# Modulated transformer block with decayed attention and a routed mixture of experts

A Trainium2 kernel in raw Bass, and a series of changes to it. Each change is traced through the code, then its result is given.

The kernel takes 2048 tokens in four chunks of 512 and runs normalization, modulation, 16-head attention with a decay factor, a residual, a router and gated expert layers. PE does the products and transposes, ACT the affine steps and exponentials, DVE the score reductions, splits and routing arithmetic, Pool part of the normalization and the negated differences, and the sync queue DMAs. The eight PSUM banks are shared out as `ps_s` (four banks of scores), `ps_t` (two for turned scores), `ps_o` (attention output) and `ps_m` (most of the rest), and the prologue and the expert layers borrow several of them. Each engine has its own instruction stream, and only counted semaphores order accesses between engines. Within a chunk, 32 head steps run in eight quads, with the score, turn, exponential and value stages of successive quads overlapped.

## The inputs

The reference program's inputs, by name, type and shape:

~~~text
L0_attn_x: float32 [8, 256, 128]
L0_attn_Wq: float32 [128, 128]
L0_attn_bq: float32 [128]
L0_attn_Wk: float32 [128, 128]
L0_attn_bk: float32 [128]
L0_attn_Wv: float32 [128, 128]
L0_attn_bv: float32 [128]
L0_attn_Wo: float32 [128, 128]
L0_attn_bo: float32 [128]
L0_attn_alpha: float32 []
L0_ffn_Wr: float32 [128, 16]
L0_ffn_Wg: float32 [16, 128, 64]
L0_ffn_Wu: float32 [16, 128, 64]
L0_ffn_Wd: float32 [16, 64, 128]
L0_ffn_Sg: float32 [128, 128]
L0_ffn_Su: float32 [128, 128]
L0_ffn_Sd: float32 [128, 128]
L0_c: float32 [8, 128]
L0_wmod: float32 [128, 768]
~~~

## The kernel

This version passes the check below. Parts that the changes do not touch are left out, as marked.

~~~python
from contextlib import ExitStack
import numpy as np
import concourse.bass as bass
from concourse import mybir
F32 = mybir.dt.float32
F32R = mybir.dt.float32r
BF16 = mybir.dt.bfloat16
ALU = mybir.AluOpType
ACT = mybir.ActivationFunctionType
AX_X = mybir.AxisListType.X
P = 128
NB, SEQ, D = 8, 256, 128
HEADS, HD = 16, 8
E, FE, FS = 16, 64, 128
EPS = 1e-5
CHUNK = 512
NCHUNK = NB * SEQ // CHUNK
TT = CHUNK // P
BPC = CHUNK // SEQ
QUAD = 4
NG = HEADS // QUAD
STEPS = BPC * HEADS
QUADS = STEPS // QUAD
SLOTS = 4
VW, VD = 32, 9
NU = E * FE // P + FS // P
ROUTED = NU - 1
STACK = SLOTS * 16
PAIR = QUAD // 2
RING = 2 * QUAD
SB = QUAD
FR = 3
GU = 4
LAG_D = 3
NEG = -3.0e38
HUGE = 3.0e38
Q_HI, Q_LO, K_LO, K_HI = range(4)
SLOT_BLOCKS = ((Q_HI, K_HI), (Q_HI, K_LO), (Q_LO, K_HI), (Q_LO, K_LO))
SPLITS = ((), (0,), (1,), (2, 3), (4,), (5, 6), (7, 8), ())
W_Q, W_K, W_V, W_O = range(4)
B_Q, B_K, B_V, B_O = range(4)
SA, CA1, SB_, CB1, GA, GB = range(6)
GA_IN, SB_IN, CB_IN, GB_IN = range(2, 6)
def build(nc, x, c_t, w_first, v_first, w_attn, vecs, alpha, w_r, w_gu, w_d, w_mod, lag, ident, out):
    x_v = x.rearrange("(n p) d -> p n d", p=P)
    out_v = out.rearrange("(n p) d -> p n d", p=P)
    cw_dram = nc.dram_tensor("cw_dram", [NCHUNK, E, CHUNK], F32)
    with ExitStack() as ctx:
        def sb(name, shape, dt=F32):
            return ctx.enter_context(nc.sbuf_tensor(name, shape, dt))
        def sem(name):
            return ctx.enter_context(nc.semaphore(name))
# ... lines 53 to 94 left out
        struck = sb("struck", [P, TT, E + 8])
        ex, rz, zs = sb("ex", [P, TT, E]), sb("rz", [P, TT]), sb("zs", [P, TT])
        cw = sb("cw", [P, TT, E])
        cw_t = sb("cw_t", [E, CHUNK])
        cwb = sb("cwb", [P, ROUTED, CHUNK])
        gate_u = sb("gate_u", [P, 2, CHUNK])
        act = sb("act", [P, FR, CHUNK])
        act_hi = sb("act_hi", [P, FR, CHUNK], F32R)
        act_lo = sb("act_lo", [P, FR, CHUNK], F32R)
        y_t = res_t
        bank = [ctx.enter_context(nc.psum_tensor(f"bank{i}", [P, CHUNK], F32)) for i in range(8)]
        ps_s, ps_t, ps_o, ps_m = bank[0:SB], bank[SB:SB + 2], bank[6], bank[7]
        ps_first = (*ps_t, ps_m, ps_o)
        ps_gu, ps_y, ps_x = bank[0:GU], bank[GU:GU + 2], bank[6]
        s = {n: sem(n) for n in (
            "ld_x0 ld_x0b ld_x ld_mod ld_mod_b ld_first ld_attn ld_decay ld_ffn nalpha_ok decay_raw decay_ok silu_ok modt_mm modt_ok modb_mm modb_ok "
            "xn_a lnt_a h_a warm_ok first_mm first_hi first_ok bo_mm bo_ok gate_a gate_b gate_c gate_ok gabo_ok vone_ok pool_init lg_init whi_ok wlo_ok "
            "stats_ok mv_ok vare_ok rstd_ok nmean_ok nmr_ok xn_ok lnt_done h_ok qk_mm qk_hi_ok qk_lo_ok v_mm v_ok "
            "s_done ttr_done nd_done t_done exp_done pv_done ot_ok c_done rs_ok norm_ok "
            "at_done at_ok wo_done rt_ok rx_done x2_ok stats2_ok mv2_ok vare2_ok rstd2_ok nmean2_ok nmr2_ok xn2_ok ln2t_done "
            "h2t_ok h2hi_ok h2lo_ok r_done lg_ok top_ok fill_ok ls_ok struck_ok ex_ok zs_ok rz_ok em_ok "
            "cw_ok cwt_done cwt_ok cw_out "
            "gate_done up_done silu_done mul_done act_ok ahi_ok alo_ok down_done yt_ok yx_done "
            "y_added").split()}
        s_st = [sem(f"stacked{g}") for g in range(NG)]
        s_cwb = [sem(f"cwb_in{u}") for u in range(ROUTED)]
        s_out = sem("out_written")
        block = ctx.enter_context(nc.Block())
        def of_chunk(ap, c):
            return ap[:, c, :]
        def xs_of(c):
            return x_all[:, c * TT:c * TT + TT, :]
        def stack_slot(eng, g, slot):
            bq, bk = SLOT_BLOCKS[slot]
            eng.dma_start(qk_st[slot:P:SLOTS, :, g, :].bitcast(F32),
                          qk[32 * g:32 * g + 32, bq:bk + 1:bk - bq, :].bitcast(F32)).then_inc(s_st[g], 16)
        def seq_cols(b):
            return slice(b * SEQ, b * SEQ + SEQ)
        @block.sync
        def _(sp):
# ... lines 135 to 148 left out
            def stack(c, g):
                if c:
                    if g == 0:
                        sp.wait_ge(s["qk_lo_ok"], c * 2 + 2)
                    sp.wait_ge(s["s_done"], (c - 1) * STEPS + 8 * g + 8)
                    for slot in range(SLOTS):
# ... lines 155 to 161 left out
            def weights_out(c):
                sp.wait_ge(s["cwt_ok"], c + 1)
                sp.dma_start(cw_dram[c], cw_t[:]).then_inc(s["cw_out"], 16)
            def weights_in(c, u):
                if c:
                    sp.wait_ge(s["mul_done"], (c - 1) * ROUTED + u + 1)
                for k in range(2):
                    e = 2 * u + k
                    sp.dma_start(cwb[k * FE:k * FE + FE, u, :],
                                 cw_dram[c, e:e + 1, :].to_broadcast([FE, CHUNK])).then_inc(s_cwb[u], 16)
# ... lines 172 to 196 left out
        def _(pool):
            nc.gpsimd.memset(nhalf[:], -0.5).then_inc(s["pool_init"], 1)
            nc.gpsimd.memset(lg[:], NEG).then_inc(s["lg_init"], 1)
            def rstd_of(c, mv_, var_, rstd_, nmean_, ready, mid, done, neg, shifted):
                pool.wait_ge(s[ready], c + 1)
                nc.gpsimd.tensor_scalar(var_[:], mv_[:, :, 1], 1.0, EPS, ALU.mult, ALU.add).then_inc(s[mid], 1)
                if c:
                    pool.wait_ge(s[shifted], c)
                nc.gpsimd.tensor_scalar(nmean_[:], mv_[:, :, 0], -1.0, None, ALU.mult).then_inc(s[neg], 1)
                pool.wait_ge(s[mid], c + 1)
                nc.gpsimd.tensor_tensor(rstd_[:], var_[:], nhalf[:], ALU.pow).then_inc(s[done], 1)
            def shift_of(c, nmean_, rstd_, nmr_, ready, mid, done):
                pool.wait_ge(s[ready], c + 1)
                pool.wait_ge(s[mid], c + 1)
                nc.gpsimd.tensor_tensor(nmr_[:], nmean_[:], rstd_[:], ALU.mult).then_inc(s[done], 1)
            def ln1(c):
                rstd_of(c, mv, var_e, rstd, nmean, "mv_ok", "vare_ok", "rstd_ok", "nmean_ok", "nmr_ok")
                shift_of(c, nmean, rstd, nmr, "rstd_ok", "nmean_ok", "nmr_ok")
            def ln2(c):
                ln2_root(c)
                ln2_shift(c)
            def ln2_root(c):
                rstd_of(c, mv2, var_e2, rstd2, nmean2, "mv2_ok", "vare2_ok", "rstd2_ok", "nmean2_ok", "nmr2_ok")
            def ln2_shift(c):
                shift_of(c, nmean2, rstd2, nmr2, "rstd2_ok", "nmean2_ok", "nmr2_ok")
            def negdiff(i, q):
                for n in range(QUAD * q, QUAD * q + QUAD):
                    pool.wait_ge(s["ttr_done"], i * STEPS + n + 1)
                    for t in range(BPC):
                        last = nc.gpsimd.tensor_scalar(sc[:, n % RING, t, :], sc[:, n % RING, t, :], -1.0,
                                                       mx[:, n % RING, t:t + 1], ALU.mult, ALU.add)
                    last.then_inc(s["nd_done"], 1)
            def chunk(i):
                for q in range(QUADS):
                    negdiff(i, q)
                    if q == 0 and i < NCHUNK - 1:
                        ln1(i + 1)
                    if q == (4 if i == NCHUNK - 1 else 6) and i:
                        ln2(i - 1)
# ... lines 236 to 254 left out
        def _(act_e):
            def affine(dst, src, at, scale, bias):
                return nc.scalar.activation(dst, src, ACT.Identity, bias=bias[:, at:at + 1],
                                            scale=scale[:, at:at + 1])
            def h1(c):
                act_e.wait_ge(s["lnt_done"], c + 1)
                for b in range(BPC):
                    last = affine(h_t[:, seq_cols(b)], ps_m[:, seq_cols(b)], c * BPC + b,
                                  mod_t[:, CA1, :], mod_t[:, SA, :])
                last.then_inc(s["h_ok"], 1)
            def xn_of(c, rstd_, nmr_, dst, ready, done, tiles=range(TT)):
                act_e.wait_ge(s[ready], c + 1)
                for t in tiles:
                    last = nc.scalar.activation(dst[:, t, :], x_all[:, c * TT + t, :], ACT.Identity,
                                                bias=nmr_[:, t:t + 1], scale=rstd_[:, t:t + 1])
                if tiles[-1] == TT - 1:
                    last.then_inc(s[done], 1)
            def qk_hi_of(c, i, ps):
                act_e.wait_ge(s["qk_mm"], c * 2 + i + 1)
                if c and i == 0:
                    act_e.wait_ge(s_st[NG - 1], c * STACK)
                nc.scalar.activation(qk[:, (Q_HI, K_HI)[i], :], ps[:], ACT.Identity,
                                     bias=vec_sb[:, (B_Q, B_K)[i]:(B_Q, B_K)[i] + 1],
                                     scale=1.0).then_inc(s["qk_hi_ok"], 1)
            def v_take(c, ps):
                act_e.wait_ge(s["v_mm"], c + 1)
                if c > 1:
                    act_e.wait_ge(s["pv_done"], (c - 1) * QUADS)
                cells = v_one[:, c % 2, 0:TT * HEADS * VW].rearrange("p (a w) -> p a w", w=VW)
                nc.scalar.activation(cells[:, :, VD:VD + HD], ps[:].rearrange("p (a d) -> p a d", d=HD),
                                     ACT.Copy).then_inc(s["v_ok"], 1)
            def out_t(c, k):
                act_e.wait_ge(s["pv_done"], c * QUADS + 4 * k + 4)
                if 2 * c + k >= 2:
                    act_e.wait_ge(s["c_done"], 2 * c + k - 1)
                nc.scalar.activation(o_t[:, k, :], ps_o[:], ACT.Copy).then_inc(s["ot_ok"], 1)
            def exps(i, q, half):
                for n in range(QUAD * q + PAIR * half, QUAD * q + PAIR * half + PAIR):
                    act_e.wait_ge(s["t_done"], i * STEPS + n + 1)
                    if n % QUAD == 0 and (i or n >= RING):
                        act_e.wait_ge(s["pv_done"], i * QUADS + n // QUAD - 1)
                    nc.scalar.activation(pr[:, n % RING, :, :].rearrange("p a b -> p (a b)"), ps_t[n % 2][:],
                                         ACT.Exp, scale=-1.0).then_inc(s["exp_done"], 1)
            def attn_take(c):
                act_e.wait_ge(s["at_done"], c + 1)
                nc.scalar.activation(attn_t[:], ps_m[:], ACT.Copy).then_inc(s["at_ok"], 1)
            def gated(c):
                act_e.wait_ge(s["wo_done"], c + 1)
                for b in range(BPC):
                    last = affine(res_t[:, seq_cols(b)], ps_m[:, seq_cols(b)], c * BPC + b, mod_t[:, GA, :], ga_bo)
                last.then_inc(s["rt_ok"], 1)
# ... lines 306 to 313 left out
            def router_exp(c):
                act_e.wait_ge(s["ls_ok"], c + 1)
                nc.scalar.activation(ex[:], ex[:], ACT.Exp).then_inc(s["ex_ok"], 1)
            def weights_take(c):
                act_e.wait_ge(s["cwt_done"], c + 1)
                if c:
                    act_e.wait_ge(s["cw_out"], 16 * c)
                nc.scalar.activation(cw_t[:], ps_m[0:E, :], ACT.Copy).then_inc(s["cwt_ok"], 1)
            def split(k):
                if k == 0:
                    act_e.wait_ge(s["ld_ffn"], 48)
                nc.scalar.activation(wgu_hi[:, k, :, :], wgu_sb[:, k, :, :], ACT.Copy)
                nc.scalar.activation(wd_hi[:, k, :], wd_sb[:, k, :], ACT.Copy).then_inc(s["whi_ok"], 1)
            def early(i, q):
                last = i == NCHUNK - 1
                if q == 3 and i:
                    (gated if last else attn_take)(i - 1)
                if q == 5 and not last:
                    qk_hi_of(i + 1, 1, ps_m)
# ... lines 333 to 354 left out
            def chunk(i):
                prev, nxt = i > 0, i < NCHUNK - 1
                for q in range(QUADS):
                    early(i, q)
                    if q:
                        exps(i, q - 1, 0)
                    elif prev:
                        exps(i - 1, QUADS - 1, 0)
                    late(i, q)
                    if q:
                        exps(i, q - 1, 1)
                    elif prev:
                        exps(i - 1, QUADS - 1, 1)
                    if q == (7 if nxt else 5) and prev:
                        xn_of(i - 1, rstd2, nmr2, xn2, "nmr2_ok", "xn2_ok")
                    if q == 1 and nxt:
                        xn_of(i + 1, rstd, nmr, xn, "nmr_ok", "xn_ok")
                    if q == 3 and i > 1:
                        router_exp(i - 2)
                    if not prev:
                        for k in SPLITS[q]:
                            split(k)
            act_e.wait_ge(s["ld_mod"], 32)
            nc.scalar.activation(silu_c[:], ct_sb[:], ACT.Silu).then_inc(s["silu_ok"], 1)
            act_e.wait_ge(s["pool_init"], 1)
            nc.scalar.activation(spare[:], nhalf[:], ACT.Exp)
            def first_hi(b):
                for k in range(2):
                    act_e.wait_ge(s["first_mm"], 2 * b + k + 1)
                    nc.scalar.activation(act_hi[:, k, seq_cols(b)], ps_first[2 * b + k][:, 0:SEQ], ACT.Identity,
                                         bias=vf_sb[:, k, 2:3], scale=vf_sb[:, k, 1:2]).then_inc(s["first_hi"], 1)
            act_e.wait_ge(s["modt_ok"], 2)
            for b, (ready, done) in enumerate((("lnt_a", "h_a"), ("lnt_done", "h_ok"))):
                act_e.wait_ge(s[ready], 1)
                affine(h_t[:, seq_cols(b)], ps_first[2 + b][:, 0:SEQ], b, mod_t[:, CA1, :],
                       mod_t[:, SA, :]).then_inc(s[done], 1)
            first_hi(0)
            act_e.wait_ge(s["ld_decay"], 32)
            act_e.wait_ge(s["nalpha_ok"], 1)
            nc.scalar.activation(decay[:], decay[:], ACT.Exp, scale=nalpha[:, 0:1]).then_inc(s["decay_raw"], 1)
            first_hi(1)
            qk_hi_of(0, 0, ps_t[0])
            qk_hi_of(0, 1, ps_t[1])
            act_e.wait_ge(s["vone_ok"], 2)
            v_take(0, ps_m)
            act_e.wait_ge(s["gabo_ok"], 1)
            for i in range(NCHUNK):
                chunk(i)
            exps(NCHUNK - 1, QUADS - 1, 0)
            exps(NCHUNK - 1, QUADS - 1, 1)
            router_exp(NCHUNK - 2)
            def upper(i, u):
                act_e.wait_ge(s["act_ok"], i * NU + u + 1)
                if i or u >= FR:
                    act_e.wait_ge(s["down_done"], i * NU + u + 1 - FR)
                nc.scalar.activation(act_hi[:, u % FR, :], act[:, u % FR, :], ACT.Copy).then_inc(s["ahi_ok"], 1)
            def y_gated(c):
                act_e.wait_ge(s["down_done"], c * NU + NU)
                for b in range(BPC):
                    at = c * BPC + b
                    last = nc.scalar.activation(y_t[:, seq_cols(b)], ps_y[c % 2][:, seq_cols(b)], ACT.Identity,
                                                scale=mod_t[:, GB, at:at + 1])
                last.then_inc(s["yt_ok"], 1)
# ... lines 418 to 457 left out
        def _(dve):
            def ln_stats(c, st, sem_st):
                for t in range(TT):
                    last = nc.vector.bn_stats(st[:, t, :], x_all[:, c * TT + t, :])
                last.then_inc(s[sem_st], 1)
            def ln_mean(c, st, mv_, sem_st, sem_mv):
                dve.wait_ge(s[sem_st], c + 1)
                for t in range(TT):
                    last = nc.vector.bn_aggr(mv_[:, t, :], st[:, t, :])
                last.then_inc(s[sem_mv], 1)
            def ln_apply0():
                dve.wait_ge(s["rstd_ok"], 1)
                for t in range(TT):
                    last = nc.vector.tensor_scalar(xn[:, t, :], x_all[:, t, :], mv[:, t, 0:1], rstd[:, t:t + 1],
                                                   ALU.subtract, ALU.mult)
                    if t == BPC - 1:
                        last.then_inc(s["xn_a"], 1)
                last.then_inc(s["xn_ok"], 1)
            def qk_lo_of(c, i, ps):
                dve.wait_ge(s["qk_hi_ok"], c * 2 + i + 1)
                bias = vec_sb[:, (B_Q, B_K)[i]:(B_Q, B_K)[i] + 1]
                nc.vector.scalar_tensor_tensor(qk[:, (Q_LO, K_LO)[i], :], ps[:], bias,
                                               qk[:, (Q_HI, K_HI)[i], :].bitcast(F32), ALU.add,
                                               ALU.subtract).then_inc(s["qk_lo_ok"], 1)
            def norm(c, k):
                heads = ps_m[:].rearrange("p (a w) -> p a w", w=VW)[:, :, 0:2 * VD].rearrange(
                    "p a (l w) -> p a l w", l=2)
                dve.wait_ge(s["c_done"], 2 * c + k + 1)
                nc.vector.reciprocal(rsum[:], heads[:, :, :, HD]).then_inc(s["rs_ok"], 1)
                dve.wait_ge(s["rs_ok"], 2 * c + k + 1)
                if c and k == 0:
                    dve.wait_ge(s["at_done"], c)
                nc.vector.tensor_tensor(attn[:, :, 2 * k:2 * k + 2, :], heads[:, :, :, 0:HD],
                                        rsum[:].unsqueeze(3).to_broadcast([P, TT * QUAD, 2, HD]),
                                        ALU.mult).then_inc(s["norm_ok"], 1)
            def residual(c):
                dve.wait_ge(s["rx_done"], c + 1)
                nc.vector.tensor_tensor(xs_of(c), xs_of(c), ps_m[:].rearrange("p (t d) -> p t d", t=TT),
                                        ALU.add).then_inc(s["x2_ok"], 1)
                dve.wait_ge(s["x2_ok"], c + 1)
            def h2_lo_of(c):
                dve.wait_ge(s["h2hi_ok"], c + 1)
                nc.vector.tensor_tensor(of_chunk(h2_lo, c), h2_t[:], of_chunk(h2_hi, c).bitcast(F32),
                                        ALU.subtract).then_inc(s["h2lo_ok"], 1)
            def r_take(c):
                dve.wait_ge(s["r_done"], c + 1)
                nc.vector.tensor_copy(lg[:, :, 0:E],
                                      ps_m[:, 0:TT * E].rearrange("p (t e) -> p t e", t=TT)).then_inc(s["lg_ok"], 1)
            def r_top(c):
                dve.wait_ge(s["lg_ok"], c + 1)
                for t in range(TT):
                    last = nc.vector.max(top8[:, t, :], lg[:, t, 0:E])
                last.then_inc(s["top_ok"], 1)
            def r_shift(c):
                dve.wait_ge(s["top_ok"], c + 1)
                nc.vector.tensor_tensor(ex[:], lg[:, :, 0:E], top8[:, :, 0:1].to_broadcast([P, TT, E]),
                                        ALU.subtract).then_inc(s["ls_ok"], 1)
            def r_fill(c):
                dve.wait_ge(s["top_ok"], c + 1)
                nc.vector.memset(top8[:, :, 2:8], NEG).then_inc(s["fill_ok"], 1)
            def r_strike(c):
                dve.wait_ge(s["fill_ok"], c + 1)
                for t in range(TT):
                    last = nc.vector.match_replace(struck[:, t, :], top8[:, t, :], lg[:, t, :], HUGE)
                last.then_inc(s["struck_ok"], 1)
            def r_sum(c):
                dve.wait_ge(s["ex_ok"], c + 1)
                nc.vector.tensor_reduce(zs[:], ex[:], AX_X, ALU.add).then_inc(s["zs_ok"], 1)
            def r_inverse(c):
                dve.wait_ge(s["zs_ok"], c + 1)
                nc.vector.reciprocal(rz[:], zs[:]).then_inc(s["rz_ok"], 1)
            def r_keep(c):
                dve.wait_ge(s["struck_ok"], c + 1)
                nc.vector.scalar_tensor_tensor(cw[:], struck[:, :, 0:E], HUGE, ex[:], ALU.is_ge,
                                               ALU.mult).then_inc(s["em_ok"], 1)
            def r_weight(c):
                dve.wait_ge(s["em_ok"], c + 1)
                dve.wait_ge(s["rz_ok"], c + 1)
                nc.vector.tensor_tensor(cw[:], cw[:], rz[:].unsqueeze(2).to_broadcast([P, TT, E]),
                                        ALU.mult).then_inc(s["cw_ok"], 1)
            def head(i, n):
                dve.wait_ge(s["s_done"], i * STEPS + n + 1)
                if i or n >= RING:
                    dve.wait_ge(s["t_done"], i * STEPS + n - RING + 1)
                for t in range(BPC):
                    last = nc.vector.tensor_tensor_reduce(
                        sc[:, n % RING, t, :], ps_s[n % SB][:, t * SEQ:t * SEQ + SEQ], decay[:, t, :],
                        1.0, NEG, ALU.mult, ALU.max, mx[:, n % RING, t:t + 1])
                last.then_inc(s["ttr_done"], 1)
            def route_a(c):
                r_take(c)
                r_top(c)
            def route_b(c):
                r_shift(c)
                r_fill(c)
                r_strike(c)
            def route_c(c):
                r_sum(c)
                r_inverse(c)
                r_keep(c)
                r_weight(c)
            def split(k):
                dve.wait_ge(s["whi_ok"], k + 1)
                nc.vector.tensor_tensor(wgu_lo[:, k, :, :], wgu_sb[:, k, :, :],
                                        wgu_hi[:, k, :, :].bitcast(F32), ALU.subtract)
                nc.vector.tensor_tensor(wd_lo[:, k, :], wd_sb[:, k, :], wd_hi[:, k, :].bitcast(F32),
                                        ALU.subtract).then_inc(s["wlo_ok"], 1)
            def early(i, q):
                if q == 2 and i:
                    norm(i - 1, 1)
                if q == 4 and i < NCHUNK - 1:
                    qk_lo_of(i + 1, 0, ps_m)
                if q == (4 if i == NCHUNK - 1 else 6) and i:
                    residual(i - 1)
                if q == (6 if i == NCHUNK - 1 else 7):
                    norm(i, 0)
# ... lines 574 to 595 left out
                    if q == (4 if nxt else 3):
                        route_c(i - 2)
            def chunk(i):
                for q in range(1 if i == 0 else 0, QUADS):
                    head(i, QUAD * q)
                    early(i, q)
                    for n in range(QUAD * q + 1, QUAD * q + QUAD):
                        head(i, n)
                    late(i, q)
                    if i == 0:
                        for k in SPLITS[q - 1]:
                            split(k)
            nc.vector.memset(attn_t[:, 0:P], 0.0).then_inc(s["warm_ok"], 1)
            for t in range(TT):
                if t % BPC == 0:
                    dve.wait_ge(s["ld_x0b" if t else "ld_x0"], 16)
                last = nc.vector.bn_stats(stats[:, t, :], x_all[:, t, :])
            last.then_inc(s["stats_ok"], 1)
            ln_mean(0, stats, mv, "stats_ok", "mv_ok")
            dve.wait_ge(s["modt_mm"], 1)
            nc.vector.tensor_copy(mod_t[:, SA, :], ps_s[0][:, 0:NB]).then_inc(s["modt_ok"], 1)
            nc.vector.tensor_scalar(mod_t[:, CA1, :], ps_s[0][:, NB:2 * NB], 1.0, None, ALU.add).then_inc(s["modt_ok"], 1)
            ln_apply0()
            dve.wait_ge(s["modb_mm"], 1)
            nc.vector.tensor_copy(mod_t[:, SB_, :], ps_s[1][:, 0:NB]).then_inc(s["modb_ok"], 1)
            nc.vector.tensor_scalar(mod_t[:, CB1, :], ps_s[1][:, NB:2 * NB], 1.0, None, ALU.add).then_inc(s["modb_ok"], 1)
            gate = mod_t[:, GA:GB + 1, :]
            nc.vector.tensor_copy(gate, ps_s[1][:, 2 * NB:4 * NB].rearrange("p (m b) -> p m b", m=2)).then_inc(s["gate_a"], 1)
            dve.wait_ge(s["ld_decay"], 32)
            nc.vector.tensor_scalar(nalpha[:], alpha_sb[:], -1.0, None, ALU.mult).then_inc(s["nalpha_ok"], 1)
            def first_lo(b, k):
                dve.wait_ge(s["first_hi"], 2 * b + k + 1)
                nc.vector.scalar_tensor_tensor(qk_st[:, k, 0, seq_cols(b)], ps_first[2 * b + k][:, 0:SEQ], vf_sb[:, k, 0:1],
                                               act_hi[:, k, seq_cols(b)].bitcast(F32), ALU.add,
                                               ALU.subtract).then_inc(s["first_ok"], 1)
            first_lo(0, 0)
            first_lo(0, 1)
            dve.wait_ge(s["decay_raw"], 1)
            nc.vector.tensor_scalar(decay[:], decay[:], float(HD) ** -0.5, None, ALU.mult).then_inc(s["decay_ok"], 1)
            dve.wait_ge(s["lg_init"], 1)
            dve.wait_ge(s["decay_ok"], 1)
            head(0, 0)
            first_lo(1, 0)
            first_lo(1, 1)
            head(0, 1)
            qk_lo_of(0, 0, ps_t[0])
            head(0, 2)
            qk_lo_of(0, 1, ps_t[1])
            dve.wait_ge(s["bo_mm"], 1)
            nc.vector.tensor_tensor(bo2[:], ps_o[:, 0:1], vec_sb[:, B_O:B_O + 1], ALU.add).then_inc(s["bo_ok"], 1)
            head(0, 3)
            dve.wait_ge(s["gate_a"], 1)
            nc.vector.tensor_scalar(gate_s[:], gate, 0.0, 2.0, ALU.is_ge, ALU.mult).then_inc(s["gate_b"], 1)
            dve.wait_ge(s["gate_b"], 1)
            nc.vector.tensor_scalar(gate_s[:], gate_s[:], -1.0, None, ALU.add).then_inc(s["gate_b"], 1)
            dve.wait_ge(s["gate_b"], 2)
            nc.vector.tensor_tensor(gate_m[:], gate, gate_s[:], ALU.mult).then_inc(s["gate_c"], 1)
            dve.wait_ge(s["gate_c"], 1)
            nc.vector.scalar_tensor_tensor(gate, gate_m[:], 0.25, gate_s[:], ALU.max, ALU.mult).then_inc(s["gate_ok"], 1)
            dve.wait_ge(s["bo_ok"], 1)
            dve.wait_ge(s["gate_ok"], 1)
            nc.vector.tensor_scalar(ga_bo[:], mod_t[:, GA, :], bo2[:, 0:1], None, ALU.mult).then_inc(s["gabo_ok"], 1)
            late(0, 0)
            for i in range(NCHUNK):
                chunk(i)
            def y_add(c):
                dve.wait_ge(s["yx_done"], c + 1)
                nc.vector.tensor_tensor(xs_of(c), xs_of(c), ps_x[:].rearrange("p (t d) -> p t d", t=TT),
                                        ALU.add).then_inc(s["y_added"], 1)
            c = NCHUNK - 1
            for i in range(NCHUNK):
                for u in range(NU):
# ... lines 668 to 670 left out
                    if u < ROUTED:
                        dve.wait_ge(s_cwb[u], 32 * (i + 1))
                        nc.vector.tensor_tensor(gate_u[:, n % 2, :], up[:], cwb[:, u, :],
                                                ALU.mult).then_inc(s["mul_done"], 1)
                        dve.wait_ge(s["mul_done"], i * ROUTED + u + 1)
                    dve.wait_ge(s["silu_done"], n + 1)
                    if n >= FR:
                        dve.wait_ge(s["alo_ok"], n + 1 - FR)
                    nc.vector.tensor_tensor(act[:, r, :], gate_u[:, n % 2, :], (gate if u < ROUTED else up)[:],
                                            ALU.mult).then_inc(s["act_ok"], 1)
                    if i and u == 5:
                        y_add(i - 1)
# ... lines 683 to 703 left out
        def _(pe):
            def mm(o, l, r, start=True, stop=True, check=True, transpose=False):
                return nc.tensor.matmul(o, l, r, start=start, stop=stop, skip_group_check=not check,
                                        is_transpose=transpose or None)
            def transpose4(dst, src):
                for t in range(TT):
                    last = mm(dst[:, t * P:t * P + P], src[:, t, :], id_f[:], transpose=True)
                return last
            def tiles(ap):
                return ap[:].rearrange("p (t k) -> p t k", t=TT)
            def lnt(c):
                pe.wait_ge(s["xn_ok"], c + 1)
                transpose4(ps_m, xn).then_inc(s["lnt_done"], 1)
            def project(c, i, ps):
                pe.wait_ge(s["h_ok"], c + 1)
                mm(ps[:], wa_sb[:, (W_Q, W_K)[i], :], h_t[:]).then_inc(s["qk_mm"], 1)
            def project_v(c, ps):
                pe.wait_ge(s["h_ok"], c + 1)
                for t in range(TT):
                    last = mm(ps[:, t * P:t * P + P], h_t[:, t * P:t * P + P], wa_sb[:, W_V, :])
                last.then_inc(s["v_mm"], 1)
            def scores(i, q):
                g, b = q // BPC, q % BPC
                if i == 0 and g == 0:
                    pe.wait_ge(s["first_ok"], 2 * b + 2)
                elif b == 0:
                    pe.wait_ge(s_st[g], (i if g == 0 else i + 1) * STACK)
                if i or q:
                    pe.wait_ge(s["ttr_done"], i * STEPS + QUAD * q)
                for t in range(BPC):
                    for j in range(QUAD):
                        rows, q0 = slice(32 * j, 32 * j + 32), b * SEQ + t * P
                        last = mm(ps_s[j][:, t * SEQ:t * SEQ + SEQ], qk_st[rows, 0, g, q0:q0 + P],
                                  qk_st[rows, 1, g, b * SEQ:b * SEQ + SEQ])
                        if t == BPC - 1:
                            last.then_inc(s["s_done"], 1)
            def turn(i, q, half):
                for n in range(QUAD * q + PAIR * half, QUAD * q + PAIR * half + PAIR):
                    pe.wait_ge(s["nd_done"], i * STEPS + n + 1)
                    if i or n >= 2:
                        pe.wait_ge(s["exp_done"], i * STEPS + n - 1)
                    for kt in range(BPC):
                        for qt in range(BPC):
                            at = kt * SEQ + qt * P
                            last = mm(ps_t[n % 2][:, at:at + P], sc[:, n % RING, qt, kt * P:kt * P + P], id_f[:],
                                      transpose=True)
                    last.then_inc(s["t_done"], 1)
            def values(i, q):
                g, b = q // BPC, q % BPC
                pe.wait_ge(s["exp_done"], i * STEPS + QUAD * q + QUAD)
                if q == 0:
                    pe.wait_ge(s["v_ok"], i + 1)
                    pe.wait_ge(s["bo_ok"], 1)
                if q % 4 == 0 and (i or q):
                    pe.wait_ge(s["ot_ok"], 2 * i + q // 4)
                for kt in range(BPC):
                    for j in range(QUAD):
                        cell = (((b * BPC + kt) * NG + g) * QUAD + j) * VW + VD * (1 - g % 2)
                        last = mm(ps_o[VW * j:VW * j + VW, b * SEQ:b * SEQ + SEQ],
                                  v_one[:, i % 2, cell:cell + VW], pr[:, (QUAD * q + j) % RING, kt, :],
                                  start=q % 4 == 0 and kt == 0, stop=q % 4 == 3 and kt == BPC - 1, check=False)
                last.then_inc(s["pv_done"], 1)
            def by_token(c, k):
                pe.wait_ge(s["ot_ok"], 2 * c + k + 1)
                transpose4(ps_m, o_t[:, k, :].rearrange("p (t k) -> p t k", t=TT)).then_inc(s["c_done"], 1)
            def attn_turn(c):
                pe.wait_ge(s["norm_ok"], 2 * c + 2)
                transpose4(ps_m, attn[:].rearrange("p (t j) g d -> p t (j g d)", t=TT)).then_inc(s["at_done"], 1)
            def project_o(c):
                pe.wait_ge(s["at_ok"], c + 1)
                mm(ps_m[:], wa_sb[:, W_O, :], attn_t[:]).then_inc(s["wo_done"], 1)
            def res_turn(c):
                pe.wait_ge(s["rt_ok"], c + 1)
                transpose4(ps_m, tiles(res_t)).then_inc(s["rx_done"], 1)
            def ln2t(c):
                pe.wait_ge(s["xn2_ok"], c + 1)
                transpose4(ps_m, xn2).then_inc(s["ln2t_done"], 1)
            def router(c):
                pe.wait_ge(s["h2t_ok"], c + 1)
                pe.wait_ge(s["h2hi_ok"], c + 1)
                for t in range(TT):
                    last = mm(ps_m[:, t * E:t * E + E], h2_t[:, t * P:t * P + P], wr_sb[:])
                last.then_inc(s["r_done"], 1)
            def weights_turn(c):
                pe.wait_ge(s["cw_ok"], c + 1)
                for t in range(TT):
                    last = mm(ps_m[0:E, t * P:t * P + P], cw[:, t, :], id_f[:], transpose=True)
                last.then_inc(s["cwt_done"], 1)
            def early(i, q):
                nxt = i < NCHUNK - 1
                if q == 2 and i:
                    if i > 1:
                        pe.wait_ge(s["lg_ok"], i - 1)
                    else:
                        pe.wait_ge(s["norm_ok"], 1)
                    by_token(i - 1, 1)
                if q == 3 and i:
                    if nxt:
                        pe.wait_ge(s["h_ok"], i + 2)
                        attn_turn(i - 1)
                    else:
                        project_o(i - 1)
                if q == 5 and nxt:
                    if i:
                        pe.wait_ge(s["rt_ok"], i)
                    else:
                        pe.wait_ge(s["qk_lo_ok"], 3)
                    project(i + 1, 1, ps_m)
                if q == 6 and i:
                    if nxt:
                        pe.wait_ge(s["qk_lo_ok"], 2 * i + 4)
                        res_turn(i - 1)
                    else:
                        pe.wait_ge(s["cwt_ok"], i - 1)
                        by_token(i, 0)
                if q == 7 and nxt:
                    pe.wait_ge(s["v_ok"], i + 2)
                    by_token(i, 0)
            def late(i, q):
# ... lines 823 to 831 left out
                if q == 2 and nxt:
                    if i:
                        pe.wait_ge(s["norm_ok"], 2 * i)
                    else:
                        pe.wait_ge(s["qk_lo_ok"], 2)
                    lnt(i + 1)
                if q == 3 and nxt:
# ... lines 839 to 854 left out
                if q == 4 and i and nxt:
                    pe.wait_ge(s["qk_lo_ok"], 2 * i + 3)
                    project_o(i - 1)
                if q == 6 and nxt:
                    if i:
                        pe.wait_ge(s["x2_ok"], i)
                    else:
                        pe.wait_ge(s["qk_lo_ok"], 4)
                    project_v(i + 1, ps_m)
                if q == 7 and i > 1 and nxt:
                    pe.wait_ge(s["norm_ok"], 2 * i + 1)
                    weights_turn(i - 2)
            def chunk(i):
                for q in range(QUADS):
                    if i == 0 and q == 1:
                        pe.wait_ge(s["qk_lo_ok"], 2)
                        turn(0, 0, 0)
                    if i or q:
                        scores(i, q)
                    early(i, q)
                    if q:
                        if i or q > 1:
                            turn(i, q - 1, 0)
                    elif i:
                        turn(i - 1, QUADS - 1, 0)
                    if q > 1:
                        values(i, q - 2)
                    elif i:
                        values(i - 1, QUADS - 2 + q)
                    late(i, q)
                    if q:
                        turn(i, q - 1, 1)
                    elif i:
                        turn(i - 1, QUADS - 1, 1)
            pe.wait_ge(s["warm_ok"], 1)
            for k in range(10):
                mm(ps_o[:, 0:P], attn_t[:, 0:P], attn_t[:, 0:P])
            pe.wait_ge(s["ld_mod"], 32)
            pe.wait_ge(s["silu_ok"], 1)
            for k, m in enumerate((SA, CA1)):
                last = mm(ps_s[0][:, k * NB:k * NB + NB], wmod_sb[:, m, :], silu_c[:])
            last.then_inc(s["modt_mm"], 1)
            pe.wait_ge(s["ld_mod_b"], 16)
            for k, m in enumerate((SB_IN, CB_IN, GA_IN, GB_IN)):
                last = mm(ps_s[1][:, k * NB:k * NB + NB], wmod_sb[:, m, :], silu_c[:])
            last.then_inc(s["modb_mm"], 1)
            pe.wait_ge(s["ld_first"], 48)
            for b, (ready, done) in enumerate((("xn_a", "lnt_a"), ("xn_ok", "lnt_done"))):
                pe.wait_ge(s[ready], 1)
                for t in range(BPC * b, BPC * b + BPC):
                    last = mm(ps_first[2 + b][:, t % BPC * P:t % BPC * P + P], xn[:, t, :], id_f[:], transpose=True)
                last.then_inc(s[done], 1)
            def first(b, k):
                mm(ps_first[2 * b + k][:, 0:SEQ], wf_sb[:, k, :], h_t[:, seq_cols(b)]).then_inc(s["first_mm"], 1)
            pe.wait_ge(s["h_a"], 1)
            first(0, 0)
            first(0, 1)
            pe.wait_ge(s["h_ok"], 1)
            first(1, 0)
            pe.wait_ge(s["modt_ok"], 2)
            pe.wait_ge(s["gate_a"], 1)
            scores(0, 0)
            first(1, 1)
            pe.wait_ge(s["ld_attn"], 32)
            project(0, 0, ps_t[0])
            project(0, 1, ps_t[1])
            pe.wait_ge(s["first_ok"], 4)
            mm(ps_o[:, 0:1], wa_sb[:, W_O, :], vec_sb[:, B_V:B_V + 1]).then_inc(s["bo_mm"], 1)
            project_v(0, ps_m)
            for i in range(NCHUNK):
                chunk(i)
            turn(NCHUNK - 1, QUADS - 1, 0)
            values(NCHUNK - 1, QUADS - 2)
            turn(NCHUNK - 1, QUADS - 1, 1)
            pe.wait_ge(s["wlo_ok"], NU)
            def part(i, u, half, done):
                dst, hi, lo = ps_gu[(2 * (i * NU + u) + half) % GU], of_chunk(h2_hi, i), of_chunk(h2_lo, i)
                mm(dst[:], wgu_hi[:, u, half, :], hi, stop=False)
                mm(dst[:], wgu_lo[:, u, half, :], hi, start=False, stop=False)
                mm(dst[:], wgu_hi[:, u, half, :], lo, start=False).then_inc(s[done], 1)
            def down(i, u):
                pe.wait_ge(s["alo_ok"], i * NU + u + 1)
# ... lines 937 to 940 left out
                mm(ps_y[i % 2][:], wd_lo[:, u, :], hi, start=False, stop=False, check=False)
                mm(ps_y[i % 2][:], wd_hi[:, u, :], lo, start=False, stop=u == NU - 1, check=False).then_inc(s["down_done"], 1)
            def y_turn(c):
                pe.wait_ge(s["yt_ok"], c + 1)
                if c:
                    pe.wait_ge(s["y_added"], c)
                transpose4(ps_x, tiles(y_t)).then_inc(s["yx_done"], 1)
# ... lines 948 to 990 left out
_OUT = ("out_0_dram", (NB * SEQ, D))
def kernel(**inputs):
# ... lines 993 to 996 left out
    def by_unit(w, shared):
        w = w.reshape(E // 2, 2, D, FE).transpose(2, 0, 1, 3).reshape(D, E // 2, P)
        return np.concatenate([w, shared.reshape(D, 1, P)], axis=1)
    w_gu = np.stack([by_unit(a["Wg"], a["Sg"]), by_unit(a["Wu"], a["Su"])], axis=2)
    w_d = np.concatenate([a["Wd"].reshape(E // 2, P, D), a["Sd"].reshape(1, P, D)]).transpose(1, 0, 2)
    def by_slot(w):
        return w.reshape(NG, QUAD, HD, *w.shape[1:]).swapaxes(0, 1).reshape(w.shape)
# ... lines 1004 to 1023 left out
    args = [nc.dram_tensor(k, v.shape, mybir.dt.from_np(v.dtype), kind="ExternalInput").ap()
            for k, v in arrays.items()]
    args.append(nc.dram_tensor(_OUT[0], _OUT[1], F32, kind="ExternalOutput").ap())
# ... lines 1027 to 1030 left out
~~~

## The check

Each version is built for the chip and then run in the instruction-level simulator with its race detector on. The run must end, and the outputs must be finite and agree with the reference within bounds. A version can fail by a data race (a PSUM bank conflict among them), a semaphore race, a deadlock, NaN or inf, wrong values, a read of memory that it has not written, or a refusal by the build. The simulator fills memory that was never written with NaN and refuses most reads of bytes that still belong to an earlier tile.

## Change 1, to the kernel above

~~~diff
--- before.py
+++ after.py
@@ -104,7 +104,6 @@
         y_t = res_t
         bank = [ctx.enter_context(nc.psum_tensor(f"bank{i}", [P, CHUNK], F32)) for i in range(8)]
         ps_s, ps_t, ps_o, ps_m = bank[0:SB], bank[SB:SB + 2], bank[6], bank[7]
-        ps_first = (*ps_t, ps_m, ps_o)
         ps_gu, ps_y, ps_x = bank[0:GU], bank[GU:GU + 2], bank[6]
         s = {n: sem(n) for n in (
             "ld_x0 ld_x0b ld_x ld_mod ld_mod_b ld_first ld_attn ld_decay ld_ffn nalpha_ok decay_raw decay_ok silu_ok modt_mm modt_ok modb_mm modb_ok "
@@ -381,22 +380,22 @@
             def first_hi(b):
                 for k in range(2):
                     act_e.wait_ge(s["first_mm"], 2 * b + k + 1)
-                    nc.scalar.activation(act_hi[:, k, seq_cols(b)], ps_first[2 * b + k][:, 0:SEQ], ACT.Identity,
+                    nc.scalar.activation(act_hi[:, k, seq_cols(b)], ps_t[k][:, seq_cols(b)], ACT.Identity,
                                          bias=vf_sb[:, k, 2:3], scale=vf_sb[:, k, 1:2]).then_inc(s["first_hi"], 1)
             act_e.wait_ge(s["modt_ok"], 2)
             for b, (ready, done) in enumerate((("lnt_a", "h_a"), ("lnt_done", "h_ok"))):
                 act_e.wait_ge(s[ready], 1)
-                affine(h_t[:, seq_cols(b)], ps_first[2 + b][:, 0:SEQ], b, mod_t[:, CA1, :],
+                affine(h_t[:, seq_cols(b)], ps_m[:, seq_cols(b)], b, mod_t[:, CA1, :],
                        mod_t[:, SA, :]).then_inc(s[done], 1)
             first_hi(0)
             act_e.wait_ge(s["ld_decay"], 32)
             act_e.wait_ge(s["nalpha_ok"], 1)
             nc.scalar.activation(decay[:], decay[:], ACT.Exp, scale=nalpha[:, 0:1]).then_inc(s["decay_raw"], 1)
             first_hi(1)
-            qk_hi_of(0, 0, ps_t[0])
+            qk_hi_of(0, 0, ps_m)
             qk_hi_of(0, 1, ps_t[1])
             act_e.wait_ge(s["vone_ok"], 2)
-            v_take(0, ps_m)
+            v_take(0, ps_o)
             act_e.wait_ge(s["gabo_ok"], 1)
             for i in range(NCHUNK):
                 chunk(i)
@@ -625,7 +624,7 @@
             nc.vector.tensor_scalar(nalpha[:], alpha_sb[:], -1.0, None, ALU.mult).then_inc(s["nalpha_ok"], 1)
             def first_lo(b, k):
                 dve.wait_ge(s["first_hi"], 2 * b + k + 1)
-                nc.vector.scalar_tensor_tensor(qk_st[:, k, 0, seq_cols(b)], ps_first[2 * b + k][:, 0:SEQ], vf_sb[:, k, 0:1],
+                nc.vector.scalar_tensor_tensor(qk_st[:, k, 0, seq_cols(b)], ps_t[k][:, seq_cols(b)], vf_sb[:, k, 0:1],
                                                act_hi[:, k, seq_cols(b)].bitcast(F32), ALU.add,
                                                ALU.subtract).then_inc(s["first_ok"], 1)
             first_lo(0, 0)
@@ -638,11 +637,11 @@
             first_lo(1, 0)
             first_lo(1, 1)
             head(0, 1)
-            qk_lo_of(0, 0, ps_t[0])
+            qk_lo_of(0, 0, ps_m)
             head(0, 2)
             qk_lo_of(0, 1, ps_t[1])
             dve.wait_ge(s["bo_mm"], 1)
-            nc.vector.tensor_tensor(bo2[:], ps_o[:, 0:1], vec_sb[:, B_O:B_O + 1], ALU.add).then_inc(s["bo_ok"], 1)
+            nc.vector.tensor_tensor(bo2[:], ps_t[0][:, 0:1], vec_sb[:, B_O:B_O + 1], ALU.add).then_inc(s["bo_ok"], 1)
             head(0, 3)
             dve.wait_ge(s["gate_a"], 1)
             nc.vector.tensor_scalar(gate_s[:], gate, 0.0, 2.0, ALU.is_ge, ALU.mult).then_inc(s["gate_b"], 1)
@@ -753,7 +752,6 @@
                 pe.wait_ge(s["exp_done"], i * STEPS + QUAD * q + QUAD)
                 if q == 0:
                     pe.wait_ge(s["v_ok"], i + 1)
-                    pe.wait_ge(s["bo_ok"], 1)
                 if q % 4 == 0 and (i or q):
                     pe.wait_ge(s["ot_ok"], 2 * i + q // 4)
                 for kt in range(BPC):
@@ -867,7 +865,7 @@
             def chunk(i):
                 for q in range(QUADS):
                     if i == 0 and q == 1:
-                        pe.wait_ge(s["qk_lo_ok"], 2)
+                        pe.wait_ge(s["bo_ok"], 1)
                         turn(0, 0, 0)
                     if i or q:
                         scores(i, q)
@@ -902,10 +900,10 @@
             for b, (ready, done) in enumerate((("xn_a", "lnt_a"), ("xn_ok", "lnt_done"))):
                 pe.wait_ge(s[ready], 1)
                 for t in range(BPC * b, BPC * b + BPC):
-                    last = mm(ps_first[2 + b][:, t % BPC * P:t % BPC * P + P], xn[:, t, :], id_f[:], transpose=True)
+                    last = mm(ps_m[:, t * P:t * P + P], xn[:, t, :], id_f[:], transpose=True)
                 last.then_inc(s[done], 1)
             def first(b, k):
-                mm(ps_first[2 * b + k][:, 0:SEQ], wf_sb[:, k, :], h_t[:, seq_cols(b)]).then_inc(s["first_mm"], 1)
+                mm(ps_t[k][:, seq_cols(b)], wf_sb[:, k, :], h_t[:, seq_cols(b)]).then_inc(s["first_mm"], 1)
             pe.wait_ge(s["h_a"], 1)
             first(0, 0)
             first(0, 1)
@@ -916,11 +914,11 @@
             scores(0, 0)
             first(1, 1)
             pe.wait_ge(s["ld_attn"], 32)
-            project(0, 0, ps_t[0])
+            project(0, 0, ps_m)
+            pe.wait_ge(s["first_ok"], 4)
             project(0, 1, ps_t[1])
-            pe.wait_ge(s["first_ok"], 4)
-            mm(ps_o[:, 0:1], wa_sb[:, W_O, :], vec_sb[:, B_V:B_V + 1]).then_inc(s["bo_mm"], 1)
-            project_v(0, ps_m)
+            mm(ps_t[0][:, 0:1], wa_sb[:, W_O, :], vec_sb[:, B_V:B_V + 1]).then_inc(s["bo_mm"], 1)
+            project_v(0, ps_o)
             for i in range(NCHUNK):
                 chunk(i)
             turn(NCHUNK - 1, QUADS - 1, 0)
~~~

The change regroups the prologue's PSUM use, putting `first` in halves of `ps_t`, its transposes and `project(0, 0)` in `ps_m`, the bias product in `ps_t[0]` and `project_v(0)` in `ps_o`, and retargets waits. Two things are to be checked: whether PE writes to one half of `ps_m` or `ps_t[k]` are safe beside reads of the other, and whether `bo_ok` covers every `ps_t` read before `turn(0, 0, 0)`.

`ps_m` is one PSUM bank. PE's loop over `b` writes its tiles `t` 0 and 1, increments `lnt_a`, waits for `xn_ok` at 1 and writes `t` 2 and 3. ACT's `affine(h_t[:, seq_cols(b)], ps_m[:, seq_cols(b)], ...)` for `b` 0 waits for `modt_ok` at 2 and `lnt_a` at 1, then reads columns 0 to 255. `xn_ok` comes from DVE, and PE's wait for `h_a` stands only after the loop, so PE's second pair may write while ACT reads. The Trainium skill's page "PSUM — Partial Sum Buffer" counts collisions by bank and quadrant, disjoint columns included. Both accesses span 128 partitions, so this is a race, and a real one on the chip.

`ps_t[0]` has the same gap: `first(1, 0)` waits for `h_ok`, while `first_hi(0)` reads the other half. `h_ok` follows the `b` 0 affine on ACT, so this is met second.

DVE's last prologue read of `ps_t` is the `bo2` add, which itself increments `bo_ok`. That place is in order, but the first already breaks the kernel.

Verdict: it fails with a data race.

Result: the version failed with a data race.

~~~text
PsumBankConflict: PSUM bank conflict (core 0): Activation READ(bank7) and the earlier PE WRITE(bank7) both use PSUM bank 7, partitions 0-31, and nothing orders them: the earlier instruction is PE instruction #20 and engine Activation is only synchronized with PE instructions through #18. Two engines may not access one 2048-byte PSUM bank within the same 32-partition quadrant at the same time, reads included and whether or not their bytes overlap (here partitions 0-127 on PE and 0-127 on Activation): the bank is one single-ported RAM per partition and the hardware does not arbitrate. On trn2 the NEFF runs to completion and NRT reports TRAINIUM_NC_ERROR_TYPE_PSUM_COLLISION (NRT_EXEC_COMPLETED_WITH_ERR, code 1004), a colliding read can return corrupted data and a colliding Activation or DVE write is mostly dropped; measured for every pairing of a PE write, an Activation read or write and a DVE read or write in one block, clean across quadrants and across banks. Order the two with a semaphore wait, or put them on different banks. (neuron-cc's scheduler fences such pairs, in a pass concourse does not run; Tile serializes the accesses to each PSUM bank.)
[cut]
~~~

## Change 2, to the kernel above

~~~diff
--- before.py
+++ after.py
@@ -108,7 +108,7 @@
         ps_gu, ps_y, ps_x = bank[0:GU], bank[GU:GU + 2], bank[6]
         s = {n: sem(n) for n in (
             "ld_x0 ld_x0b ld_x ld_mod ld_mod_b ld_first ld_attn ld_decay ld_ffn nalpha_ok decay_raw decay_ok silu_ok modt_mm modt_ok modb_mm modb_ok "
-            "xn_a lnt_a h_a warm_ok first_mm first_hi first_ok bo_mm bo_ok gate_a gate_b gate_c gate_ok gabo_ok vone_ok pool_init lg_init whi_ok wlo_ok "
+            "xn_a lnt_a h_a first_mm first_hi first_ok bo_mm bo_ok gate_a gate_b gate_c gate_ok gabo_ok vone_ok pool_init lg_init whi_ok wlo_ok "
             "stats_ok mv_ok vare_ok rstd_ok nmean_ok nmr_ok xn_ok lnt_done h_ok qk_mm qk_hi_ok qk_lo_ok v_mm v_ok "
             "s_done ttr_done nd_done t_done exp_done pv_done ot_ok c_done rs_ok norm_ok "
             "at_done at_ok wo_done rt_ok rx_done x2_ok stats2_ok mv2_ok vare2_ok rstd2_ok nmean2_ok nmr2_ok xn2_ok ln2t_done "
@@ -605,7 +605,6 @@
                     if i == 0:
                         for k in SPLITS[q - 1]:
                             split(k)
-            nc.vector.memset(attn_t[:, 0:P], 0.0).then_inc(s["warm_ok"], 1)
             for t in range(TT):
                 if t % BPC == 0:
                     dve.wait_ge(s["ld_x0b" if t else "ld_x0"], 16)
@@ -886,9 +885,6 @@
                         turn(i, q - 1, 1)
                     elif i:
                         turn(i - 1, QUADS - 1, 1)
-            pe.wait_ge(s["warm_ok"], 1)
-            for k in range(10):
-                mm(ps_o[:, 0:P], attn_t[:, 0:P], attn_t[:, 0:P])
             pe.wait_ge(s["ld_mod"], 32)
             pe.wait_ge(s["silu_ok"], 1)
             for k, m in enumerate((SA, CA1)):
~~~

The change removes the `attn_t` memset, its semaphore `warm_ok` and the ten matmuls that PE issued into `ps_o` before its first real work. Two things are to be checked: whether every remaining read of `attn_t` follows a write by `attn_take`, and whether the `start` flags in `values` set up accumulation in `ps_o` without any earlier matmul there.

`project_o(c)` passes `attn_t[:]` to PE and first waits for `at_ok` at `c + 1`. `attn_take` increments `at_ok` once per call, on the activation that writes all of `attn_t[:]`. The removed memset touched only `attn_t[:, 0:P]`, and the ten removed matmuls were what consumed it. Each `project_o` therefore reads columns that ACT has already written. `warm_ok` loses its name, its increment and its wait together.

In `values` the flag is `start=q % 4 == 0 and kt == 0`. At `q` 0 four matmuls carry it, one for each 32-partition slice `VW * j`, so all four quadrants are covered. The Trainium skill's page "PSUM — Partial Sum Buffer" says such a matmul clears the written-bits of the whole bank in its quadrants. Columns 0 to 255 are then overwritten at `q` 0, and columns 256 to 511 at `q` 1, where the bits are clear. `q` 2 and 3 add to both halves before `out_t` reads `ps_o[:]` at `pv_done` 4. The sums depend on no earlier matmul in that bank.

Verdict: it passes the check.

Result: the version passed the check.

## Change 3, on top of change 2

~~~diff
--- before.py
+++ after.py
@@ -651,6 +651,23 @@
             nc.vector.tensor_tensor(gate_m[:], gate, gate_s[:], ALU.mult).then_inc(s["gate_c"], 1)
             dve.wait_ge(s["gate_c"], 1)
             nc.vector.scalar_tensor_tensor(gate, gate_m[:], 0.25, gate_s[:], ALU.max, ALU.mult).then_inc(s["gate_ok"], 1)
+            for k in range(2):
+                dve.wait_ge(s["first_hi"], k + 1)
+                nc.vector.scalar_tensor_tensor(qk_st[:, k, 0, :], ps_t[k][:], vf_sb[:, k, 0:1],
+                                               act_hi[:, k, :].bitcast(F32), ALU.add,
+                                               ALU.subtract).then_inc(s["first_ok"], 1)
+            dve.wait_ge(s["bo_mm"], 1)
+            nc.vector.tensor_tensor(bo2[:], ps_s[2][:, 0:1], vec_sb[:, B_O:B_O + 1], ALU.add).then_inc(s["bo_ok"], 1)
+            dve.wait_ge(s["decay_raw"], 1)
+            nc.vector.tensor_scalar(decay[:], decay[:], float(HD) ** -0.5, None, ALU.mult).then_inc(s["decay_ok"], 1)
+            dve.wait_ge(s["lg_init"], 1)
+            dve.wait_ge(s["decay_ok"], 1)
+            head(0, 0)
+            qk_lo_of(0, 0, ps_m)
+            head(0, 1)
+            qk_lo_of(0, 1, ps_o)
+            for n in range(2, QUAD):
+                head(0, n)
             dve.wait_ge(s["bo_ok"], 1)
             dve.wait_ge(s["gate_ok"], 1)
             nc.vector.tensor_scalar(ga_bo[:], mod_t[:, GA, :], bo2[:, 0:1], None, ALU.mult).then_inc(s["gabo_ok"], 1)
@@ -724,7 +741,7 @@
             def scores(i, q):
                 g, b = q // BPC, q % BPC
                 if i == 0 and g == 0:
-                    pe.wait_ge(s["first_ok"], 2 * b + 2)
+                    pe.wait_ge(s["first_ok"], 2)
                 elif b == 0:
                     pe.wait_ge(s_st[g], (i if g == 0 else i + 1) * STACK)
                 if i or q:
@@ -752,7 +769,7 @@
                 pe.wait_ge(s["exp_done"], i * STEPS + QUAD * q + QUAD)
                 if q == 0:
                     pe.wait_ge(s["v_ok"], i + 1)
-                    pe.wait_ge(s["bo_ok"], 1)
+                    pe.wait_ge(s["qk_lo_ok"], 2)
                 if q % 4 == 0 and (i or q):
                     pe.wait_ge(s["ot_ok"], 2 * i + q // 4)
                 for kt in range(BPC):
~~~

The change inserts a further DVE run of prologue steps before `ga_bo`, lowers the `first_ok` threshold in `scores`, and makes `values` wait for `qk_lo_ok`. Two things are to be checked: whether `ps_t`, `ps_s[2]`, `ps_m`, `ps_o` and `decay` hold the intended operands when the inserted instructions use them, and whether the counts of `ttr_done`, `qk_lo_ok` and `first_ok` still match their waits.

The first inserted instruction reads `ps_t[0][:]` behind one wait, `first_hi` at 1, which `first_lo(0, 0)` already needed. Earlier on DVE both prologue `qk_lo_of` calls have run, and their increments satisfy PE's `pe.wait_ge(s["qk_lo_ok"], 2)` before `turn(0, 0, 0)`. The turn also needs `nd_done` at 1, which Pool gives after `head(0, 0)`. For `n` 0 it writes four 128-column transposes across `ps_t[0]`. On PE, DVE's waits up to here reach no further than the bias product that increments `bo_mm`, which is issued before the turn. The read and those writes share one bank on all partitions, with no order between them. The intended operand is gone too, because `project(0, 0, ps_t[0])` has overwritten it.

The counts are off as well. Four repeated heads add four to `ttr_done`, `qk_lo_ok` would reach 4 and `first_ok` 6. `decay` would be scaled twice, and `bo2` taken from a bank of scores. These instructions stand behind the first read in DVE's FIFO queue, so the bank race is met first.

Verdict: it fails with a data race.

Result: the version failed with a data race.

~~~text
PsumBankConflict: PSUM bank conflict (core 0): DVE READ(bank4) and the earlier PE WRITE(bank4) both use PSUM bank 4, partitions 0-31, and nothing orders them: the earlier instruction is PE instruction #33 and engine DVE is only synchronized with PE instructions through #25. Two engines may not access one 2048-byte PSUM bank within the same 32-partition quadrant at the same time, reads included and whether or not their bytes overlap (here partitions 0-127 on PE and 0-127 on DVE): the bank is one single-ported RAM per partition and the hardware does not arbitrate. On trn2 the NEFF runs to completion and NRT reports TRAINIUM_NC_ERROR_TYPE_PSUM_COLLISION (NRT_EXEC_COMPLETED_WITH_ERR, code 1004), a colliding read can return corrupted data and a colliding Activation or DVE write is mostly dropped; measured for every pairing of a PE write, an Activation read or write and a DVE read or write in one block, clean across quadrants and across banks. Order the two with a semaphore wait, or put them on different banks. (neuron-cc's scheduler fences such pairs, in a pass concourse does not run; Tile serializes the accesses to each PSUM bank.)
[cut]
~~~

## Change 4, to the kernel above

~~~diff
--- before.py
+++ after.py
@@ -725,7 +725,7 @@
             def scores(i, q):
                 g, b = q // BPC, q % BPC
                 if i == 0 and g == 0:
-                    pe.wait_ge(s["first_ok"], 2 * b + 2)
+                    pe.wait_ge(s["first_ok"], 2)
                 elif b == 0:
                     pe.wait_ge(s_st[g], (i if g == 0 else i + 1) * STACK)
                 if i or q:
@@ -753,7 +753,7 @@
                 pe.wait_ge(s["exp_done"], i * STEPS + QUAD * q + QUAD)
                 if q == 0:
                     pe.wait_ge(s["v_ok"], i + 1)
-                    pe.wait_ge(s["bo_ok"], 1)
+                    pe.wait_ge(s["qk_lo_ok"], 2)
                 if q % 4 == 0 and (i or q):
                     pe.wait_ge(s["ot_ok"], 2 * i + q // 4)
                 for kt in range(BPC):
~~~

The change makes both first-group `scores` calls of chunk 0 wait for `first_ok` at 2, and makes `values` wait for `qk_lo_ok` at 2 instead of `bo_ok`. Two things are to be checked: whether all four `first_lo` writes to `qk_st` precede `scores(0, 1)`, and whether the `bo2` read of `ps_o` precedes the first write by `values(0, 0)`.

`first_lo` increments `first_ok` once per call, four times in all. `scores(0, 0)` kept its threshold: with `b` 0 the old expression was already 2, and it reads columns 0 to 255, written by `first_lo(0, 0)` and `first_lo(0, 1)`. `scores(0, 1)` is issued in `chunk(0)`. PE's prologue has `pe.wait_ge(s["first_ok"], 4)` before the bias product, ahead of every chunk. Matmuls start in program order, so all four writes to `qk_st` precede `scores(0, 1)` although its own wait now asks for 2.

`values(0, 0)` waits for `exp_done` at 4. ACT reaches its first `exps` only after `act_e.wait_ge(s["gabo_ok"], 1)`. DVE increments `gabo_ok` on the `ga_bo` instruction, which stands behind `dve.wait_ge(s["bo_ok"], 1)`, and `bo_ok` is the completion of the `bo2` read of `ps_o`. The chain `bo_ok`, `gabo_ok`, `exp_done` therefore orders that read before the first `values` write. The new wait for `qk_lo_ok` at 2 was already met before `turn(0, 0, 0)` and cannot block.

Verdict: it passes the check.

Result: the version passed the check.

## Change 5, to the kernel above

~~~diff
--- before.py
+++ after.py
@@ -866,15 +866,13 @@
                     weights_turn(i - 2)
             def chunk(i):
                 for q in range(QUADS):
-                    if i == 0 and q == 1:
-                        pe.wait_ge(s["qk_lo_ok"], 2)
-                        turn(0, 0, 0)
                     if i or q:
                         scores(i, q)
                     early(i, q)
                     if q:
-                        if i or q > 1:
-                            turn(i, q - 1, 0)
+                        if i == 0 and q == 1:
+                            pe.wait_ge(s["v_ok"], 1)
+                        turn(i, q - 1, 0)
                     elif i:
                         turn(i - 1, QUADS - 1, 0)
                     if q > 1:
~~~

The change moves `turn(0, 0, 0)` behind `scores(0, 1)` and replaces its wait for `qk_lo_ok` at 2 by one for `v_ok` at 1. Two things are to be checked: whether both `qk_lo_of` reads of `ps_t` finish before `turn(0, 0, 0)` writes there, and whether `ttr_done` at 4 and `v_ok` at 1 can be reached without that turn.

`turn(0, 0, 0)` writes both banks of `ps_t`. On PE it now follows `scores(0, 1)`, which waits for `ttr_done` at `QUAD * q`, that is 4. The fourth increment comes from `head(0, 3)`, and in DVE's program `qk_lo_of(0, 0, ps_t[0])` and `qk_lo_of(0, 1, ps_t[1])` stand before that head. VectorE's queue is strict FIFO, so both reads are done when the count reaches 4. ACT's reads are done too, since `qk_lo_of` waits for `qk_hi_ok`. PE matmuls start in program order, so the turn cannot overtake the wait in `scores(0, 1)`.

Heads 0 to 3 need `s_done` up to 4 from `scores(0, 0)`, and the steps between them need the projections and `bo_mm`; PE issues all of these before `chunk(0)`. `v_ok` comes from `v_take(0, ps_m)`, fed by `project_v(0, ps_m)`, also in the prologue. The turn announces itself through `t_done`. ACT waits for that in `exps`, after `v_take`, and in chunk 0 `head` waits for it only from `n >= RING`, head 8. Neither count hangs on the turn.

Verdict: it passes the check.

Result: the version passed the check.

## Change 6, to the kernel above

~~~diff
--- before.py
+++ after.py
@@ -625,7 +625,7 @@
             nc.vector.tensor_scalar(nalpha[:], alpha_sb[:], -1.0, None, ALU.mult).then_inc(s["nalpha_ok"], 1)
             def first_lo(b, k):
                 dve.wait_ge(s["first_hi"], 2 * b + k + 1)
-                nc.vector.scalar_tensor_tensor(qk_st[:, k, 0, seq_cols(b)], ps_first[2 * b + k][:, 0:SEQ], vf_sb[:, k, 0:1],
+                nc.vector.scalar_tensor_tensor(qk_st[:, k, 0, seq_cols(b)], ps_t[k][:, seq_cols(b)], vf_sb[:, k, 0:1],
                                                act_hi[:, k, seq_cols(b)].bitcast(F32), ALU.add,
                                                ALU.subtract).then_inc(s["first_ok"], 1)
             first_lo(0, 0)
@@ -638,7 +638,7 @@
             first_lo(1, 0)
             first_lo(1, 1)
             head(0, 1)
-            qk_lo_of(0, 0, ps_t[0])
+            qk_lo_of(0, 0, ps_m)
             head(0, 2)
             qk_lo_of(0, 1, ps_t[1])
             dve.wait_ge(s["bo_mm"], 1)
~~~

The change makes DVE's `first_lo` read `ps_t[k]` at `seq_cols(b)` instead of `ps_first`, and makes its `qk_lo_of(0, 0)` read `ps_m` instead of `ps_t[0]`. Two things are to be checked: whether `ps_t[k][:, seq_cols(1)]` holds the product of `first(1, k)` when `first_lo(1, k)` reads it, and whether `ps_m` holds the product of `project(0, 0)` when `qk_lo_of` reads it.

`ps_first` is `(*ps_t, ps_m, ps_o)`. PE's `first(b, k)` still writes `ps_first[2 * b + k][:, 0:SEQ]`, so `first(1, 0)` goes to `ps_m` and `first(1, 1)` to `ps_o`. Up to then `ps_t[0]` has received only `first(0, 0)`, in columns 0 to 255. `first_lo(1, 0)` now reads `ps_t[0]` at `seq_cols(1)`, columns 256 to 511. Its wait, `first_hi` at 3, rests on `first_mm` at 3 and says nothing of a write to those columns. The first write to those columns is `project(0, 0, ps_t[0])`, which PE issues after `scores(0, 0)`, `first(1, 1)` and the wait for `ld_attn`, and no DVE wait up to here covers that write. The read has no write ordered in front of it and meets columns that were never filled.

`qk_lo_of(0, 0, ps_m)` is a second fault. `project(0, 0)` writes `ps_t[0]`, while `ps_m` carries `first(1, 0)` and then `project_v(0, ps_m)`. It stands behind `first_lo(1, 0)` and `head(0, 1)` in DVE's program, so the unwritten read comes first.

Verdict: it reads memory that it has not written, or goes out of bounds.

Result: the version read memory that it had not written, or went out of bounds.

~~~text
RuntimeError: Attempt to read data for psum tensor bank4 (id: 5) accessed memory that's uninitialized
~~~

## Change 7, on top of change 2

~~~diff
--- before.py
+++ after.py
@@ -752,7 +752,6 @@
                 pe.wait_ge(s["exp_done"], i * STEPS + QUAD * q + QUAD)
                 if q == 0:
                     pe.wait_ge(s["v_ok"], i + 1)
-                    pe.wait_ge(s["bo_ok"], 1)
                 if q % 4 == 0 and (i or q):
                     pe.wait_ge(s["ot_ok"], 2 * i + q // 4)
                 for kt in range(BPC):
@@ -866,7 +865,7 @@
             def chunk(i):
                 for q in range(QUADS):
                     if i == 0 and q == 1:
-                        pe.wait_ge(s["qk_lo_ok"], 2)
+                        pe.wait_ge(s["bo_ok"], 1)
                         turn(0, 0, 0)
                     if i or q:
                         scores(i, q)
~~~

The change takes the `bo_ok` wait out of `values` and puts it before `turn(0, 0, 0)` in place of the wait for `qk_lo_ok` at 2. Two things are to be checked: whether DVE's increment of `bo_ok` comes only after both `qk_lo_of` reads of `ps_t` are complete, and whether every `values` write to `ps_o` remains behind the `bo2` read.

`bo_ok` is incremented by DVE's `bo2` add. Ahead of it in DVE's program come `qk_lo_of(0, 0, ps_t[0])`, `head(0, 2)`, `qk_lo_of(0, 1, ps_t[1])` and the wait for `bo_mm`. VectorE takes its queue strictly in order, so when the add completes both reads of `ps_t` are over. Each `qk_lo_of` had itself waited for ACT's `qk_hi_ok`, so ACT's reads of those banks are over too. PE issues the bias product behind `bo_mm`, both projections and `scores(0, 0)` before `chunk(0)`, so the increment does not depend on the turn that waits for it.

`values` is called in `chunk` from `q` 2 on for chunk 0, and later for the rest. The moved wait stands at `q` 1 of chunk 0, earlier in PE's program than all of them. Matmuls start and complete in program order, so each `values` write to `ps_o` starts after `bo_ok` has reached 1, which is after the `bo2` read of `ps_o[:, 0:1]`. One increment serves every later chunk, because the count never falls.

Verdict: it passes the check.

Result: the version passed the check.
